# A change to a kernel

A Trainium2 kernel in raw Bass. Each change is traced through the code before it is run; then its result is given, and at the end why.

## The inputs

From the reference program:

~~~python
kernel_name = 'mk_metaformer_d4_conv_nchw512_r4_8f98a1'
~~~

The reference program's inputs, by name, type and shape:

~~~text
x: float32 [2, 128, 48, 48]
L0_conv_gn_w: float32 [128]
L0_conv_gn_b: float32 [128]
L0_conv_qkv_w: float32 [384, 128, 3, 3]
L0_conv_qkv_b: float32 [384]
L0_conv_scale: float32 [8]
L0_conv_out_w: float32 [128, 128, 3, 3]
L0_conv_out_b: float32 [128]
L0_ffn_gate_w: float32 [128, 8]
L0_ffn_w1: float32 [8, 128, 512]
L0_ffn_b1: float32 [8, 512]
L0_ffn_w2: float32 [8, 512, 128]
L0_ffn_b2: float32 [8, 128]
L0_ffn_ln_g: float32 [128]
L0_ffn_ln_b: float32 [128]
L1_conv_Wq: float32 [16, 128]
L1_conv_bq: float32 [16]
L1_conv_Wk: float32 [16, 128]
L1_conv_bk: float32 [16]
L1_conv_Wv: float32 [128, 128]
L1_conv_bv: float32 [128]
L1_ffn_Wr: float32 [128, 8]
L1_ffn_br: float32 [8]
L1_ffn_W1: float32 [8, 128, 512]
L1_ffn_b1: float32 [8, 512]
L1_ffn_W2: float32 [8, 512, 128]
L1_ffn_b2: float32 [8, 128]
L2_conv_conv_w: float32 [32, 128, 1, 1]
L2_conv_conv_b: float32 [32]
L2_conv_conv_k_w: float32 [1, 2, 1, 1]
L2_conv_conv_k_b: float32 [1]
L2_conv_conv_k2_w: float32 [1, 2, 1, 1]
L2_conv_conv_k2_b: float32 [1]
L2_conv_conv_kernel_w: float32 [25, 1, 1, 1]
L2_conv_conv_kernel_b: float32 [25]
L2_conv_conv_kernel2_w: float32 [9, 1, 1, 1]
L2_conv_conv_kernel2_b: float32 [9]
L2_conv_adap_bias: float32 [32]
L2_conv_atrous_bias: float32 [32]
L2_conv_fuse_w: float32 [128, 64, 1, 1]
L2_conv_fuse_b: float32 [128]
L2_ffn_weight: float32 [128, 128]
L2_ffn_bias: float32 [128]
L3_conv_dw_w: float32 [128, 1, 3, 3]
L3_conv_dw_b: float32 [128]
L3_conv_bn1_g: float32 [128]
L3_conv_bn1_b: float32 [128]
L3_conv_bn1_m: float32 [128]
L3_conv_bn1_v: float32 [128]
L3_conv_pw_w: float32 [128, 128, 1, 1]
L3_conv_pw_b: float32 [128]
L3_conv_bn2_g: float32 [128]
L3_conv_bn2_b: float32 [128]
L3_conv_bn2_m: float32 [128]
L3_conv_bn2_v: float32 [128]
L3_ffn_router_w: float32 [128, 8]
L3_ffn_w1: float32 [8, 128, 256]
L3_ffn_w2: float32 [8, 256, 128]
L3_ffn_w3: float32 [8, 128, 256]
~~~

## The kernel

This version passes the check below. Parts that the changes do not touch are left out, as marked.

~~~python
import concourse.bass as bass
from concourse import mybir
from concourse.alu_op_type import AluOpType as ALU
from contextlib import ExitStack
F32 = mybir.dt.float32
F32R = mybir.dt.float32r
BF16 = mybir.dt.bfloat16
I32 = mybir.dt.int32
ACT = mybir.ActivationFunctionType
AX = mybir.AxisListType
ds = bass.ds
B, C, H, W = 2, 128, 48, 48
ROWS = B * H
TR = 8
T = TR * W
NT = ROWS // TR
TB = H // TR
NTOK = ROWS * W
NC = NTOK // 128
CH = T // 128
PW = W + 2
PF = W + 4
NH, DH = 8, 16
E = 8
QY, QX = 3, 8
WY, WX = QY + 6, QX + 6
KEYS = WY * WX
NQ = QY * QX
SPI = H // QY
NBLK = W // QX
HG = NH // 2
# ... lines 32 to 35 left out
PARTS = 2
JUDGED = C + E
TILES = {top: (top * (NTOK // PARTS) + E * 127) // 128 for top in (1, 2)}
# ... lines 39 to 48 left out
class Params:
    def __init__(self, columns):
        self.at, n = {}, 0
        for name, width in columns:
            self.at[name] = (n, width)
            n += width
        self.width = n
    def __getitem__(self, name):
        return self.at[name]
PARAMS = Params([
# ... lines 59 to 61 left out
    ("gn_w", 1), ("gn_b", 1), ("qkv_b", 3), ("scale", NH), ("out_b", 1), ("ln_g", 1), ("ln_b", 1),
# ... lines 63 to 72 left out
class Stage:
    def __init__(self, nc, name):
        self.nc, self.name, self.sems, self.ctx = nc, name, [], ExitStack()
    def sb(self, name, shape, dt=F32):
        return self.ctx.enter_context(self.nc.sbuf_tensor(f"{self.name}_{name}", shape, dt))
    def ps(self, name, shape=(128, 512), dt=F32):
        return self.ctx.enter_context(self.nc.psum_tensor(f"{self.name}_{name}", list(shape), dt))
    def sem(self, name):
        s = self.nc.alloc_semaphore(f"{self.name}_{name}")
        self.sems.append(s)
        return s
# ... lines 84 to 90 left out
def rows48(ap):
    return ap.rearrange("p (r w) -> p r w", w=W)
# ... lines 93 to 96 left out
def tile(tensor, t):
    return tensor[:, ds(t * TR, TR), :]
def layer_norm(nc, P, name, X, eps, out, loads=()):
    HELD = 4
    with Stage(nc, name) as s:
# ... lines 102 to 108 left out
        rows_turned, copied, measured, step, root_in, root_out, scale_ready = map(
            s.sem, ("rows_turned", "copied", "measured", "step", "root_in", "root_out", "scale_ready"))
        normed_by_dve, normed_by_act, turned_back, stored = map(s.sem, ("normed_by_dve", "normed_by_act", "turned_back", "stored"))
        by_dve, by_act = range(CH - 1), range(CH - 1, CH)
        with nc.Block() as block:
            @block.sync
            def _(sp):
                for target, source, arrived in loads:
                    sp.dma_start(target, source).then_inc(arrived, 16)
            @block.tensor
            def _(pe):
                for t in range(NT):
# ... lines 121 to 125 left out
                for t in range(NT):
# ... lines 127 to 134 left out
            def _(act):
                act.preload_act_table(ACT.Sqrt)
                for t in range(NT):
# ... lines 138 to 143 left out
                for t in range(NT + LAG):
                    if t < NT:
# ... lines 146 to 152 left out
                    if k >= 0:
                        act.wait_ge(turned_back, k + 1)
                        act.activation(out[:, k * TR:(k + 1) * TR, :], rows48(back[k % HELD][:, 0:T]), ACT.Copy).then_inc(stored, 1)
            @block.vector
            def _(dve):
                link = Chain(dve, step)
                for t in range(NT):
# ... lines 160 to 174 left out
                for t in range(NT):
# ... lines 176 to 188 left out
def group_norm(nc, P, XN, high, low, full, weights, weights_high, weights_low, weights_loaded, tables, tables_rounded, tables_loaded, clears, cleared):
    with Stage(nc, "gn") as s:
# ... lines 191 to 197 left out
        step, moments_ready, grouped_ready, inv_ready, rstd_ready, affine_ready, weights_split, second_ready = map(
            s.sem, ("step", "moments_ready", "grouped_ready", "inv_ready", "rstd_ready", "affine_ready", "weights_split", "second_ready"))
        side_rounded = s.sem("side_rounded")
        def inside(image, b):
            return image[:, b * PW + 1:b * PW + 1 + H, 1:1 + W]
        with nc.Block() as block:
            @block.sync
            def _(sp):
                for target, source in clears:
                    sp.dma_start(target, source).then_inc(cleared, 16)
            @block.gpsimd
            def _(pool):
# ... lines 210 to 216 left out
                for rounded, given in zip(tables_rounded, tables):
                    last = pool.tensor_copy(rounded[0:1 + QY + QX, :, :], given[:, :, :])
                last.then_inc(side_rounded, 1)
                pool.wait_ge(side_rounded, 2)
                pool.tensor_scalar(tables_rounded[1][0:1, :, :], P("scale", rows=1).rearrange("p (h a) -> p h a", a=1)
                                   .broadcast_to([1, NH, NQ]), -1.0, None, ALU.mult)
# ... lines 223 to 225 left out
            def _(dve):
                link = Chain(dve, step)
                for b in range(B):
                    for t in range(TB):
                        last = dve.bn_stats(stats[:, b, t, :], XN[:, b * H + t * TR:b * H + (t + 1) * TR, :].rearrange("p r w -> p (r w)"))
# ... lines 231 to 258 left out
            def _(act):
                act.wait_ge(weights_loaded, 32)
                act.activation(weights_high, weights, ACT.Copy).then_inc(weights_split, 1)
                act.wait_ge(inv_ready, 1)
                act.activation(rstd[:, :], inv[:, :], ACT.Sqrt).then_inc(rstd_ready, 1)
                act.wait_ge(affine_ready, 1)
                act.activation(full[:, H:2 * H, :], XN[:, H:2 * H, :], ACT.Identity, bias=shift[:, 1:2], scale=gain[:, 1:2])
                act.activation(inside(high, 1), XN[:, H:2 * H, :], ACT.Identity, bias=shift[:, 1:2], scale=gain[:, 1:2]).then_inc(second_ready, 1)
def attention_layer(nc, P, high, low, wqkv_high, wqkv_low, wout, masks, query_side, V, Q, K, X):
    STRIPS = B * SPI
# ... lines 269 to 280 stand in the diff
        probs = [s.sb(f"probs{u}", [KEYS, 2, 2, HG * NQ]) for u in range(2)]
        columns = [s.sb(f"columns{u}", [KEYS, 2, 2, VA]) for u in range(2)]
        inv = [s.sb(f"inv{u}", [HG * NQ, 4]) for u in range(2)]
        own = [s.sb(f"own{u}", [HG * NQ, 4, HG]) for u in range(2)]
        normed = [s.sb(f"normed{u}", [HG * NQ, 2, C]) for u in range(2)]
        strip = [s.sb(f"strip{k}", [128, QY, W]) for k in range(2)]
        scores = [s.ps(f"scores{u}") for u in range(2)]
        turned_v = [s.ps(f"turned_v{u}") for u in range(2)]
        mixed = [s.ps(f"mixed{u}") for u in range(2)]
        turned_o = [s.ps(f"turned_o{u}") for u in range(2)]
        conv = [mixed[0], mixed[1], turned_o[0]]
        lengths = [turned_o[1], turned_v[1]]
        wout_high, wout_low = wqkv_high[:, :, 0:C], wqkv_low[:, :, 0:C]
        conv_ready, conv_used, skipped, step = map(s.sem, ("conv_ready", "conv_used", "skipped", "step"))
# ... lines 295 to 302 stand in the diff
            s.sem, ("scored", "exped", "v_turned", "v_ready", "mixed_ready", "sums_inverted", "own_ready", "normed_ready",
                    "o_turned", "o_stored", "strip_rounded", "strip_split"))
        out_ready, out_used = map(s.sem, ("out_ready", "out_used"))
        images = (Q, K, V)
        taps = lambda w_high, w_low: [(tap, w, x) for tap in range(9) for w, x in ((w_high, high), (w_high, low), (w_low, high))]
        into, out_of = taps(wqkv_high, wqkv_low), taps(wout_high, wout_low)
        HALF = 14
        def rows_of(t):
            return slice(t * TR, (t + 1) * TR)
        def corner(n):
            k = n // UPS
            return min(max(k % SPI * QY - 3, 0), H - WY) + k // SPI * H
        def last_tile(n):
            return (corner(n) + WY - 1) // TR
        def windows(image, n):
            at = n % UPS * 2
            first, second = (min(max(bx * QX - 3, 0), W - WX) for bx in (at, at + 1))
# ... lines 320 to 322 left out
            return buffer.rearrange("p g (y x) -> p g y x", x=WX)
        def strip_of(image, k):
            return image[:, k * QY:(k + 1) * QY, :].rearrange("p y x -> p (y x)")
        def variant(n, g):
            k, bx = n // UPS % SPI, n % UPS * 2 + g
            return ((k > 0) + (k == SPI - 1)) * 3 + (bx > 0) + (bx == NBLK - 1)
        def padded_rows(image, k):
            row = k // SPI * PW + k % SPI * QY + 1
            return image[:, row:row + QY, 1:1 + W]
        with nc.Block() as block:
# ... lines 333 to 346 stand in the diff
                    pool.tensor_tensor(X[:, rows_of(t), :], X[:, rows_of(t), :], V[:, rows_of(t), :], ALU.add).then_inc(skipped, 1)
                def split_queries(k):
                    pool.wait_ge(parts_rounded, k + 1)
                    pool.tensor_tensor(parts[k % 2][:, 1, :], strip_of(Q, k), parts[k % 2][:, 0, :], ALU.subtract).then_inc(parts_split, 1)
                def stage(n):
                    u = n % HELD
                    pool.wait_ge(keys_rounded, n + 1)
                    pool.tensor_tensor(held(keys[u][:, 1, :, :]), windows(K, n), held(keys[u][:, 0, :, :]), ALU.subtract).then_inc(keys_split, 1)
                    if n >= HELD:
                        pool.wait_ge(v_turned, n - HELD + 1)
                    pool.wait_ge(conv_used, last_tile(n) * 3 + 3)
                    pool.tensor_copy(held(values[u][:, :, :]), windows(V, n)).then_inc(values_staged, 1)
                def split_strip(k):
                    pool.wait_ge(strip_rounded, k + 1)
                    pool.tensor_tensor(padded_rows(low, k), strip[k % 2][:, :, :], padded_rows(high, k), ALU.subtract).then_inc(strip_split, 1)
                for t in range(NT):
                    add_skip(t)
                pool.memset(queries[1][:, :, :, :].bitcast(F32), 0.0).then_inc(zeroed[1], 1)
                for u in range(2):
# ... lines 366 to 374 stand in the diff
                    stage(n)
                    k = n // UPS
                    if n % UPS == 0 and k <= 9:
                        pool.wait_ge(weights_rounded, 1)
                        pool.tensor_tensor(wout_low[:, k - 1, :], wout[:, k - 1, :], wout_high[:, k - 1, :], ALU.subtract).then_inc(weights_split, 1)
                    if n % UPS == 1 and k + 1 < STRIPS:
                        split_queries(k + 1)
                    if n % UPS == 1 and k >= 2:
                        split_strip(k - 2)
# ... lines 384 to 386 left out
            def _(pe):
                def convolve(t, c, first, last):
                    b, i = t // TB, t % TB
                    for k in range(first, last):
                        tap, w, x = into[k]
                        row = b * PW + i * TR + tap // 3
                        done = pe.matmul(rows48(conv[c][:, 0:T]), w[:, tap, c * C:(c + 1) * C], x[:, row:row + TR, tap % 3:tap % 3 + W],
                                         start=k == 0, stop=k == len(into) - 1)
                    return done
                def sum_heads(m, t):
                    pe.wait_ge(squared[m], t + 1)
                    if t > 0:
                        pe.wait_ge(inv_ready[m], t)
                    pe.matmul(lengths[m][:, 0:T], P("same_head"), squares[m][:, :, :].rearrange("p r w -> p (r w)"), start=True, stop=True).then_inc(summed[m], 1)
# ... lines 401 to 407 stand in the diff
                    for g in range(2):
# ... lines 409 to 415 stand in the diff
                    last.then_inc(scored, 1)
                def turn_values(n):
                    u = n % 2
                    pe.wait_ge(values_staged, n + 1)
                    if n >= 2:
                        pe.wait_ge(v_ready, n - 1)
                    elif n == 1:
                        pe.wait_ge(inv_ready[1], NT)
                    for g in range(2):
                        last = pe.transpose(turned_v[u][0:KEYS, g * C:(g + 1) * C], values[n % HELD][:, g, :], P("identity"))
                    last.then_inc(v_turned, 1)
                def weigh(n):
# ... lines 428 to 432 left out
                    else:
                        pe.wait_ge(conv_used, NT * 3)
# ... lines 435 to 439 left out
                def turn(n):
# ... lines 441 to 444 left out
                    for g in range(2):
                        target = turned_o[u][:, 0:2 * HG * NQ].rearrange("c (r g x) -> c r g x", g=2, x=QX)[:, :, g, :]
                        last = pe.transpose(target, normed[u][:, g, :], P("identity", rows=HG * NQ, width=HG * NQ))
                    last.then_inc(o_turned, 1)
                def convolve_out(t):
                    b, i = t // TB, t % TB
                    pe.wait_ge(strip_split, b * SPI + min(i * TR + TR, H - 1) // QY + 1)
                    if t >= 2:
                        pe.wait_ge(out_used, t - 1)
                    for k, (tap, w, x) in enumerate(out_of):
                        row = b * PW + i * TR + tap // 3
                        last = pe.matmul(rows48(scores[t % 2][:, 0:T]), w[:, tap, :], x[:, row:row + TR, tap % 3:tap % 3 + W],
                                         start=k == 0, stop=k == len(out_of) - 1)
                    last.then_inc(out_ready, 1)
                for t in range(NT):
# ... lines 460 to 476 left out
                for t in range(NT):
                    convolve_out(t)
            @block.scalar
            def _(act):
                act.preload_act_table(ACT.Sqrt)
                def evacuate(t, c):
                    act.wait_ge(conv_ready, t * 3 + c + 1)
                    act.activation(images[c][:, rows_of(t), :], rows48(conv[c][:, 0:T]), ACT.Identity, bias=P("qkv_b", first=c, width=1)).then_inc(conv_used, 1)
                def root(m, t):
                    act.wait_ge(inv_ready[m], t + 1)
                    act.activation(squares[m][:, :, :], factor[m][:, :, :], ACT.Sqrt, scale=P("channel_scale")).then_inc(factor_ready[m], 1)
# ... lines 488 to 494 stand in the diff
                    act.activation(padded_rows(high, k), strip[k % 2][:, :, :], ACT.Copy).then_inc(strip_rounded, 1)
                for t in range(NT):
                    evacuate(t, 0)
                    if t == NT - 2:
                        for k in range(2):
                            round_queries(k)
                    evacuate(t, 1)
                    root(0, t)
                    act.wait_ge(skipped, t + 1)
# ... lines 504 to 507 left out
                for n in range(UNITS):
                    u, k = n % 2, n // UPS
                    act.wait_ge(scored, n + 1)
                    if n >= 2:
                        act.wait_ge(mixed_ready, n - 1)
                    act.activation(probs[u][:, :, :, :].rearrange("k g p q -> k (g p q)"), scores[u][0:KEYS, 0:2 * NH * NQ], ACT.Exp).then_inc(exped, 1)
# ... lines 514 to 518 left out
                    if n % UPS == 0 and k + 2 < STRIPS:
                        round_queries(k + 2)
                    if n % UPS == 2 and k >= 1:
# ... lines 522 to 524 left out
            def _(dve):
                link = Chain(dve, step)
                def square(m, t):
                    dve.wait_ge(conv_used, t * 3 + m + 1)
                    dve.tensor_tensor(squares[m][:, :, :], images[m][:, rows_of(t), :], images[m][:, rows_of(t), :], ALU.mult).then_inc(squared[m], 1)
                def invert(m, t):
                    dve.wait_ge(summed[m], t + 1)
                    link(dve.tensor_scalar(factor[m][:, :, :], rows48(lengths[m][:, 0:T]), 1e-6, None, ALU.add))
                    dve.reciprocal(factor[m][:, :, :], factor[m][:, :, :]).then_inc(inv_ready[m], 1)
                def scale(m, t):
                    dve.wait_ge(factor_ready[m], t + 1)
                    dve.tensor_tensor(images[m][:, rows_of(t), :], images[m][:, rows_of(t), :], squares[m][:, :, :], ALU.mult).then_inc(scaled[m], 1)
                def round_keys(n):
                    dve.wait_ge(scaled[1], last_tile(n) + 1)
                    if n >= HELD:
                        dve.wait_ge(scored, n - HELD + 1)
# ... lines 541 to 555 left out
                def gather(n):
                    u, k = n % 2, n // UPS
                    dve.wait_ge(o_turned, n + 1)
                    if n % UPS == 0 and k >= 2:
                        dve.wait_ge(strip_split, k - 1)
                    at = n % UPS * 2 * QX
                    dve.tensor_reduce(strip[k % 2][:, :, at:at + 2 * QX],
                                      turned_o[u][:, 0:2 * HG * NQ].rearrange("c (h y x) -> c y x h", h=HG, y=QY), AX.X, ALU.add).then_inc(o_stored, 1)
                for t in range(NT):
# ... lines 565 to 568 left out
                    if t == NT - 3:
                        dve.memset(queries[0][:, :, :, :].bitcast(F32), 0.0).then_inc(zeroed[0], 1)
                    if t == NT - 2:
# ... lines 572 to 582 left out
                for t in range(NT):
# ... lines 584 to 597 left out
def mixture(nc, P, name, X, room, eps, judge, bias, top, renormalise, w_in, w_out, b2, act_func, weights_loaded, loads, slots, slots_cleared, results,
            earlier, ones, second=None, gated_unit=False):
    G = GROUP
    NP = NC // PARTS
    TP = NP // CH
# ... lines 603 to 607 left out
    SENT = 1.3 * NP * top
    COST = 1.45 if gated_unit else 1.95
    norm_at = [26.0 * b for b in range(PARTS)]
    sent_at = [24.0 + SENT * b for b in range(PARTS)]
    expert_at = [26.0 + SENT + max(SENT, tiles * COST) * b for b in range(PARTS)]
    weights_at = [max(norm_at[b] + 22, min(norm_at[-1] + 25, expert_at[0] - 7)) + b * 0.5 for b in range(PARTS)]
    fetched_at = [at + tiles * COST + 6.0 for at in expert_at]
    FETCH = [(tiles - 4) * COST] * (PARTS - 1) + [SENT]
    MOVES = NP * top
    with Stage(nc, name) as s:
        both = range(PARTS)
# ... lines 619 to 650 left out
        rows_turned, rows_copied, x_turned_ready, xg_ready, own_ready, pre_ready, gate_ready, h_ready, out_ready, y_ready, back_turned, added = map(
            s.sem, ("rows_turned", "rows_copied", "x_turned_ready", "xg_ready", "own_ready", "pre_ready", "gate_ready", "h_ready",
                    "out_ready", "y_ready", "back_turned", "added"))
        measured, root_in, root_out, scale_ready, tokens_ready, kept_ready, picked, ranked, slots_ready, codes_ready, exp_in, exp_out, landed, mixing, step = (
            [s.sem(f"{n}{b}") for b in both] for n in (
                "measured", "root_in", "root_out", "scale_ready", "tokens_ready", "kept_ready", "picked", "ranked", "slots_ready",
                "codes_ready", "exp_in", "exp_out", "landed", "mixing", "step"))
        folded, biased, w_scaled, table_loaded = map(s.sem, ("folded", "biased", "w_scaled", "table_loaded"))
        x_loaded = [s.sem(f"x_loaded{u}") for u in range(XIN)]
        stored = [s.sem(f"stored{u}") for u in range(2)]
        fetched = [[s.sem(f"fetched{b}{i}") for i in range(TP)] for b in both]
# ... lines 662 to 682 left out
        with nc.Block() as block:
            @block.tensor
            def _(pe):
                def part(b):
                    for t in range(TP):
                        yield norm_at[b] + t
                        n = b * TP + t
# ... lines 690 to 696 left out
                    yield norm_at[b] + 18
                    pe.wait_ge(rows_copied, (b + 1) * TP)
# ... lines 699 to 705 left out
                    for r in range(-2, tiles + 2):
                        yield expert_at[b] + r * COST
# ... lines 708 to 724 left out
                        if 0 <= r - 2 < tiles:
                            if r == 2:
                                pe.wait_ge(codes_ready[b], 1)
                            load(r - 2)
                            pe.wait_ge(h_ready, n - 2 + 1)
                            if n >= 4:
                                pe.wait_ge(y_ready, n - 4 + 1)
                            e = expert(r - 2)
                            for c in range(HC):
                                last = pe.matmul(out[n % 2][:, 0:C], h[(n - 2) % HELD][:, c * 128:(c + 1) * 128],
# ... lines 735 to 741 stand in the diff
                        if n >= 2:
                            pe.wait_ge(added, n - 1)
                        if top == 2:
                            pe.wait_ge(mixing[b], 2 * i + 2)
                        else:
                            pe.wait_ge(fetched[b][i], 16 * CH)
                        for j in range(CH):
                            last = pe.transpose(turned[n % 2][:, j * C:(j + 1) * C], tokens[b][:, i * CH + j, :], P("identity"))
                        last.then_inc(back_turned, 1)
                def fold():
                    yield expert_at[0] - 12
# ... lines 753 to 758 left out
                weave(*[part(b) for b in both], *([fold()] if second else []))
            @block.scalar
            def _(act):
                def part(b):
                    if b == 0:
                        act.preload_act_table(ACT.Sqrt)
                    for t in range(TP):
                        yield norm_at[b] + t + 0.5
                        n = b * TP + t
                        act.wait_ge(rows_turned, n + 1)
                        act.activation(rows[b][:, t * CH:(t + 1) * CH, :].rearrange("p n c -> p (n c)"), turned[n % 2][:, 0:CH * JUDGED], ACT.Copy).then_inc(rows_copied, 1)
                    yield norm_at[b] + 8
# ... lines 771 to 773 left out
                    for j in range(NP):
                        yield norm_at[b] + 11 + 0.3 * j
# ... lines 776 to 781 left out
                    if second:
                        yield norm_at[b] + 17
                        act.wait_ge(tokens_ready[b], TP)
# ... lines 785 to 788 left out
                    if top == 2:
                        yield weights_at[b]
# ... lines 791 to 794 left out
                    if b == 0:
                        yield expert_at[0] - 5
                        act.preload_act_table(act_func)
                    for r in range(-2, tiles + 3):
                        yield expert_at[b] + r * COST + 0.1
# ... lines 800 to 824 left out
                def fold():
                    yield expert_at[0] - 9
# ... lines 827 to 829 left out
                weave(*[part(b) for b in both], *([fold()] if second else []))
            @block.vector
            def _(dve):
                def part(b):
                    link = Chain(dve, step[b])
                    dve.memset(counted[b][:, NP, :], 0.0)
                    for t in range(TP):
                        yield norm_at[b] + t + 1
                        dve.wait_ge(rows_copied, b * TP + t + 1)
# ... lines 839 to 841 left out
                    yield norm_at[b] + 7
# ... lines 843 to 865 left out
                    yield norm_at[b] + 11
# ... lines 867 to 887 left out
                    yield norm_at[b] + 19
# ... lines 889 to 900 left out
                    yield norm_at[b] + 24
# ... lines 902 to 912 left out
                    if top == 2:
                        yield weights_at[b] + 3
# ... lines 915 to 923 left out
                    for r in range(-2, tiles + 2):
                        yield expert_at[b] + r * COST + 0.2
# ... lines 926 to 952 left out
                    for i in range(TP + 1):
                        yield fetched_at[b] + (i + 1) * FETCH[b] / TP + 3
                        if i < TP and top == 2:
# ... lines 956 to 969 left out
                        if i >= 1:
                            n = b * TP + i - 1
                            dve.wait_ge(back_turned, n + 1)
                            dve.tensor_tensor(tile(X, n), tile(X, n), rows48(turned[n % 2][:, 0:T]), ALU.add).then_inc(added, 1)
                def fold():
                    yield expert_at[0] - 5
# ... lines 976 to 978 left out
                weave(*[part(b) for b in both], *([fold()] if second else []))
            @block.gpsimd
            def _(pool):
                def part(b):
                    yield sent_at[b]
# ... lines 984 to 995 left out
                    yield fetched_at[b]
# ... lines 997 to 1000 left out
                    for n in range(NP):
                        for k in range(top):
                            if b < PARTS - 1:
# ... lines 1004 to 1006 left out
                weave(*[part(b) for b in both])
            @block.sync
            def _(sp):
                def fetch(b):
                    for i in range(groups):
                        yield expert_at[b] + max((i - 2) * G, i * 0.1 - 2) * COST
                        g = b * groups + i
                        if i == 0:
                            sp.wait_ge(landed[b], 16 * NP * top)
                        if g >= XIN:
                            sp.wait_ge(x_turned_ready, until(g - XIN))
                        sp.dma_start(x_in[g % XIN][:, :, :], of_group(slots[b], i)).then_inc(x_loaded[g % XIN], 16)
                def store(b):
                    for i in range(groups):
                        yield expert_at[b] + (i + 1) * G * COST + 5
                        g = b * groups + i
                        sp.wait_ge(y_ready, until(g))
                        sp.dma_start(of_group(results[b], i), y[g % 2][:, :, :]).then_inc(stored[g % 2], 16)
                for target, source, arrived in loads:
                    sp.dma_start(target, source).then_inc(arrived, 16)
                weave(*[program(b) for b in both for program in (fetch, store)])
def attention(nc, P, XN, X):
    KEYS = H * W
# ... lines 1030 to 1039 left out
    with Stage(nc, "at") as s:
# ... lines 1041 to 1043 left out
        with ExitStack() as first:
            proj = [first.enter_context(nc.psum_tensor(f"at_proj{m}", [128, 512], F32)) for m in range(2)]
            values = [first.enter_context(nc.psum_tensor(f"at_values{u}", [128, 512], F32)) for u in range(2)]
            projected, copied, proj_used, valued, values_used = map(s.sem, ("projected", "copied", "proj_used", "valued", "values_used"))
            with nc.Block() as block:
                @block.tensor
                def _(pe):
                    for t in range(NT):
                        for m, weights in enumerate(("wq", "wk")):
                            if t:
                                pe.wait_ge(proj_used, 2 * t - 1 + m)
                            pe.matmul(rows48(proj[m][0:128, 0:T]), P(weights), XN[:, t * TR:(t + 1) * TR, :], start=True, stop=True).then_inc(projected, 1)
# ... lines 1056 to 1061 left out
                def _(act):
                    for t in range(NT):
# ... lines 1064 to 1070 left out
                def _(dve):
                    dve.memset(v[:, :, C:VC], 1.0)
                    for t in range(NT):
# ... lines 1074 to 1092 left out
        q_staged, sampled_ready, sampled_used, peaks_ready, peaks_turned, peaks_staged, scored, exped, mixed_ready, normed_ready, mix_turned, added, step = map(
            s.sem, ("q_staged", "sampled_ready", "sampled_used", "peaks_ready", "peaks_turned", "peaks_staged", "scored", "exped",
                    "mixed_ready", "normed_ready", "mix_turned", "added", "step"))
        peak_step, inv_ready = s.sem("peak_step"), s.sem("inv_ready")
# ... lines 1097 to 1103 left out
        with nc.Block() as block:
            @block.gpsimd
            def _(pool):
                pool.tensor_copy(staged[0][:, :], q[:, 0:T]).then_inc(q_staged, 1)
                def stage(g, u, b, after):
                    if after is not None:
                        pool.wait_ge(scored, g * KC + SCORES)
# ... lines 1111 to 1113 left out
            def _(pe):
# ... lines 1115 to 1142 left out
                def body(g, u, b, after):
                    pe.wait_ge(peaks_staged, g + 1)
                    for n in range(KC):
                        pe.wait_ge(exped, g * KC + n + 1)
                        pe.matmul(scores[n % SCORES][:, 0:T], k[:, (b * KC + n) * 128:(b * KC + n + 1) * 128], staged[u][:, :],
                                  start=True, stop=True).then_inc(scored, 1)
# ... lines 1149 to 1158 left out
                pe.sem_inc(scored, SCORES)
# ... lines 1160 to 1166 left out
            def _(act):
                act.preload_act_table(ACT.Exp)
                act.sem_inc(exped, SCORES)
                def body(g, u, b, after):
                    for n in range(KC):
                        act.wait_ge(scored, g * KC + n + 1 + SCORES)
# ... lines 1173 to 1230 left out
def dynamic_conv(nc, P, XN, X):
    TAPS = 10
    CM = 32
    with Stage(nc, "dc") as s:
# ... lines 1235 to 1246 left out
        kernels_ready, part_ready, f_rounded, f_split, rounded, split = map(
            s.sem, ("kernels_ready", "part_ready", "f_rounded", "f_split", "rounded", "split"))
        zeroed, step, mean_ready, g_pre, g_ready, bias_pre, pre_ready, act_taken, dve_taken, filters_ready, conv_ready, conv_used = map(
            s.sem, ("zeroed", "step", "mean_ready", "g_pre", "g_ready", "bias_pre", "pre_ready", "act_taken", "dve_taken",
                    "filters_ready", "conv_ready", "conv_used"))
        def copy_of_f(t, j):
            b, i = t // TB, t % TB
            row = b * PF + i * TR + 2
            first = 1 if j == 3 else 0
            return F[j * CM:(j + 1) * CM, row:row + TR, first + 2 - j:2 - j + W], first
        with nc.Block() as block:
            @block.gpsimd
            def _(pool):
                pool.memset(F[:, :, :], 0.0).then_inc(zeroed, 1)
# ... lines 1261 to 1265 left out
            def _(pe):
                for t in range(NT):
# ... lines 1268 to 1270 left out
                    pe.matmul(rows48(pre[t % 2][:, 0:T]), P("conv_w"), XN[:, t * TR:(t + 1) * TR, :], start=True, stop=True).then_inc(pre_ready, 1)
# ... lines 1272 to 1275 left out
                for b in range(B):
                    pe.wait_ge(f_split, b + 1)
                    pe.wait_ge(split, b + 1)
                    with pe.Fori(0, TB // 2) as i:
                        for u in range(2):
# ... lines 1281 to 1284 left out
                            for k, (tap, w, x) in enumerate(products):
                                last = pe.matmul(rows48(conv[u][:, 0:T]), w[:, b, tap, :],
                                                 x[:, ds(i * (2 * TR) + (b * PF + u * TR + tap % 5), TR), 4 * (tap // 5):4 * (tap // 5) + W],
# ... lines 1288 to 1290 left out
            def _(act):
                act.preload_act_table(ACT.Relu)
                act.wait_ge(zeroed, 1)
                for t in range(NT):
                    act.wait_ge(pre_ready, t + 1)
                    for j in range(2):
                        target, first = copy_of_f(t, j)
                        last = act.activation(target, rows48(pre[t % 2][j * CM:(j + 1) * CM, 0:T])[:, :, first:W], ACT.Relu,
# ... lines 1299 to 1302 left out
                act.wait_ge(dve_taken, NT)
                act.wait_ge(act_taken, NT)
# ... lines 1305 to 1313 left out
            def _(dve):
# ... lines 1315 to 1318 left out
                dve.tensor_scalar(mean[:, :], sums[:, :], 1.0 / (H * W), None, ALU.mult).then_inc(mean_ready, 1)
                dve.wait_ge(zeroed, 1)
                for t in range(NT):
                    dve.wait_ge(pre_ready, t + 1)
                    for j in range(2, 4):
                        target, first = copy_of_f(t, j)
                        last = dve.tensor_scalar(target, rows48(pre[t % 2][j * CM:(j + 1) * CM, 0:T])[:, :, first:W],
# ... lines 1326 to 1349 left out
                with dve.Fori(0, NT // 2) as i:
# ... lines 1351 to 1354 left out
def quantised(nc, P, U, X):
    with Stage(nc, "qf") as s:
        sums, totals = s.sb("sums", [128, 2]), s.sb("totals", [128, 2])
        shifted, sign, weight = (s.sb(n, [128, C]) for n in ("shifted", "sign", "weight"))
        y = [s.sb(f"y{u}", [128, TR, W]) for u in range(2)]
        level = [s.sb(f"level{u}", [128, TR, W]) for u in range(2)]
        sums_ps = s.ps("sums_ps")
        product = [s.ps(f"product{u}") for u in range(2)]
        step, sums_ready, totals_ready, shifted_ready, sign_ready, weight_ready, product_ready, y_ready, y_used, rounding = map(
            s.sem, ("step", "sums_ready", "totals_ready", "shifted_ready", "sign_ready", "weight_ready", "product_ready", "y_ready", "y_used", "rounding"))
        with nc.Block() as block:
            @block.tensor
            def _(pe):
# ... lines 1368 to 1370 left out
                with pe.Fori(0, NT // 2) as i:
# ... lines 1372 to 1376 left out
            def _(act):
# ... lines 1378 to 1381 left out
                with act.Fori(0, NT // 2) as i:
# ... lines 1383 to 1388 left out
            def _(dve):
# ... lines 1390 to 1401 left out
                with dve.Fori(0, NT // 2) as i:
# ... lines 1403 to 1423 left out
def pruned(nc, P, XN, X):
    with Stage(nc, "pr") as s:
        XP = s.sb("xp", [128, B * PW, PW])
        acc = s.sb("acc", [128, H, W])
        H1 = s.sb("h1", [128, ROWS, W])
# ... lines 1429 to 1433 left out
        zeroed, step, padded, inv_ready, root_ready, affine, diagonal_ready, conv_ready, conv_used, acc_ready, h1_ready = map(
            s.sem, ("zeroed", "step", "padded", "inv_ready", "root_ready", "affine", "diagonal_ready", "conv_ready", "conv_used", "acc_ready", "h1_ready"))
        weight_ready, mixed_ready = map(s.sem, ("weight_ready", "mixed_ready"))
        image = lambda tensor, b: tensor[:, b * H:(b + 1) * H, :]
        with nc.Block() as block:
            @block.gpsimd
            def _(pool):
                pool.memset(XP[:, :, :], 0.0).then_inc(zeroed, 1)
            @block.tensor
            def _(pe):
                pe.wait_ge(diagonal_ready, 1)
                pe.wait_ge(padded, 2)
                with pe.Fori(0, TB // 2) as i:
                    for u in range(2):
                        pe.wait_ge(conv_used, i * 2 + (u + 1))
                        for tap in range(9):
                            last = pe.matmul(rows48(conv[u][:, 0:T]), diagonal[:, tap, :],
                                             XP[:, ds(i * (2 * TR) + (PW + u * TR + tap // 3), TR), tap % 3:tap % 3 + W], start=tap == 0, stop=tap == 8)
# ... lines 1452 to 1459 left out
            def _(act):
                act.preload_act_table(ACT.Sqrt)
                act.sem_inc(conv_used, FREE)
                act.wait_ge(zeroed, 1)
                for b in range(B):
                    act.activation(XP[:, b * PW + 1:b * PW + 1 + H, 1:1 + W], image(XN, b), ACT.Copy).then_inc(padded, 1)
# ... lines 1466 to 1474 left out
                with act.Fori(0, NT // 2) as i:
# ... lines 1476 to 1479 left out
            def _(dve):
# ... lines 1481 to 1495 left out
                link(dve.tensor_scalar(acc[:, :, :], XP[:, 0:H, 0:W], P("dw_w", width=1), None, ALU.mult))
                for tap in range(1, 9):
                    done = dve.scalar_tensor_tensor(acc[:, :, :], XP[:, tap // 3:tap // 3 + H, tap % 3:tap % 3 + W], P("dw_w", first=tap, width=1),
# ... lines 1499 to 1515 left out
def build(nc, x, params, masks, query_side, wqkv_in, wout_in, w1_0, w2_0, b2_0, w1_1, w2_1, b2_1, w13_3, w2_3, out):
    IN, OUT, BESIDE = E * (512 + 4), E * 512, E * C
    slots, results = ([nc.dram_tensor(f"{n}{b}", (SLOTS[2] * 128, C), F32, kind="Internal").ap() for b in range(PARTS)] for n in ("slots", "results"))
    with ExitStack() as ctx:
        sb = lambda name, shape, dt=F32: ctx.enter_context(nc.sbuf_tensor(name, shape, dt))
        X = sb("X", [128, ROWS, W])
        U = sb("U", [128, ROWS, W])
# ... lines 1523 to 1529 left out
        def P(name, rows=128, first=0, width=None):
            at, w = PARAMS[name]
            return params_sb[0:rows, at + first:at + first + (width or w - first)]
        def images(tensor):
            return tensor[:, :, :].rearrange("p (b r) w -> p b (r w)", b=B)
        with Stage(nc, "given") as s:
            parts = s.sb("parts", [128, 4, E])
            sums = s.ps("sums")
            params_loaded, parts_ready, summed = map(s.sem, ("params_loaded", "parts_ready", "summed"))
            with nc.Block() as block:
                @block.sync
                def _(sp):
                    sp.dma_start(params_sb[:, :], params).then_inc(params_loaded, 16)
                    sp.dma_start(images(X), x.rearrange("b c h w -> c b (h w)")).then_inc(loaded, 16)
                    sp.wait_ge(loaded, 16)
                @block.tensor
                def _(pe):
                    pe.wait_ge(parts_ready, 1)
                    pe.matmul(sums[:, 0:4 * E], P("ones"), parts[:, :, :].rearrange("p k e -> p (k e)"), start=True, stop=True).then_inc(summed, 1)
                @block.vector
                def _(dve):
                    dve.memset(zeros[:, :], 0.0)
                    dve.wait_ge(params_loaded, 16)
                    dve.tensor_copy(parts[:, 1, :], P("gate_1"))
                    dve.tensor_copy(parts[:, 2, :], P("gate_3"))
                    dve.tensor_scalar(parts[:, 0, :], P("gate_0"), P("ln_g"), None, ALU.mult)
                    dve.tensor_scalar(parts[:, 3, :], P("gate_0"), P("ln_b"), None, ALU.mult).then_inc(parts_ready, 1)
# ... lines 1557 to 1563 left out
                    for k, layer in enumerate((0, 1, 3)):
                        dve.scalar_tensor_tensor(judge[layer][:, C:JUDGED], sums[:, k * E:(k + 1) * E], -1.0 / C, parts[:, k, :], ALU.mult, ALU.add)
        with ExitStack() as layer:
            lsb = lambda name, shape, dt=F32, side="left": layer.enter_context(nc.sbuf_tensor(name, shape, dt, side=side))
# ... lines 1568 to 1570 left out
            query_side_sb = lsb("query_side_sb", [128, NH, NQ], F32R)
            high, low, wqkv_high, wqkv_low = (lsb(name, shape, F32R) for name, shape in (
                ("high", [128, B * PW, PW]), ("low", [128, B * PW, PW]), ("wqkv_high", [128, 9, 3 * C]), ("wqkv_low", [128, 9, 3 * C])))
            with ExitStack() as given:
                wqkv, masks_in, side_in, full = (given.enter_context(nc.sbuf_tensor(name, shape, F32, side="right")) for name, shape in (
                    ("wqkv", [128, 27 * C]), ("masks_in", [1 + QY + QX, 9, KEYS]), ("side_in", [1 + QY + QX, NH, NQ]), ("full", [128, ROWS, W])))
                layer_norm(nc, P, "ln0", X, 1e-6, U, loads=[(wqkv[:, :], wqkv_in, conv_loaded), (flat(wout), wout_in, conv_loaded),
                                                            (masks_in[:, :, :], masks, masks_loaded), (side_in[:, :, :], query_side, masks_loaded)])
                group_norm(nc, P, U, high, low, full, wqkv[:, :], flat(wqkv_high), flat(wqkv_low), conv_loaded,
                           (masks_in, side_in), (masks_sb, query_side_sb), masks_loaded,
                           [(slots[b].rearrange("(a p) c -> p a c", p=128), zeros[:, :].rearrange("p (a c) -> p a c", a=1).broadcast_to([128, SLOTS[2], C]))
                            for b in range(PARTS)], slots_cleared)
            Q, K = (lsb(n, [128, ROWS, W], F32, side="right") for n in ("Q", "K"))
            attention_layer(nc, P, high, low, wqkv_high, wqkv_low, wout, masks_sb, query_side_sb, U, Q, K, X)
        in_a, out_a, beside_a = sb("in_a", [128, IN]), sb("out_a", [128, OUT]), sb("beside_a", [128, BESIDE])
        with ExitStack() as until_3:
            in_b, out_b, beside_b = (until_3.enter_context(nc.sbuf_tensor(n, [128, width], F32)) for n, width in (
                ("in_b", IN), ("out_b", OUT), ("beside_b", BESIDE)))
            mixture(nc, P, "m1", X, U, 1e-5, judge[0], router_bias[:, :], 2, False, in_a[:, :], out_a, beside_a, ACT.Gelu, (loaded_0, 48),
                    [(in_a[:, :], w1_0, loaded_0), (out_a[:, :], w2_0, loaded_0), (beside_a[:, :], b2_0, loaded_0),
                     (in_b[:, :], w1_1, loaded_1), (out_b[:, :], w2_1, loaded_1), (beside_b[:, :], b2_1, loaded_1)],
                    slots, (slots_cleared, 16 * PARTS), results, earlier, ones, second=1e-5)
            layer_norm(nc, P, "ln2", X, 1e-6, U)
            attention(nc, P, U, X)
            mixture(nc, P, "m3", X, U, 1e-5, judge[1], P("br"), 1, False, in_b[:, :], out_b, beside_b, ACT.Gelu, (loaded_1, 48),
                    [(in_a[:, 0:OUT], w13_3, loaded_3), (out_a[:, 0:OUT // 2], w2_3, loaded_3)],
                    slots, (slots_cleared, 16 * PARTS), results, earlier, ones)
# ... lines 1598 to 1603 left out
        mixture(nc, P, "m7", X, U, 1e-5, judge[3], None, 2, True, in_a[:, 0:OUT], out_a, None, ACT.Silu, (loaded_3, 32), [],
                slots, (slots_cleared, 16 * PARTS), results, earlier, ones, gated_unit=True)
        with Stage(nc, "store") as s:
            stored = s.sem("stored")
            with nc.Block() as block:
                @block.sync
                def _(sp):
                    sp.dma_start(out.rearrange("b c h w -> c b (h w)"), images(X)).then_inc(stored, 16)
                    sp.wait_ge(stored, 16)
def _pack(given):
# ... lines 1614 to 1625 left out
    def below(a, *at):
        out = np.zeros((128, np.asarray(a).reshape(np.shape(a)[0], -1).shape[1]), f)
        for row in at:
# ... lines 1629 to 1676 left out
    for n in (1, 2):
        for part in "gbmv":
            values[f"bn{n}_{part}"] = column(g[f"L3_conv_bn{n}_{part}"])
    packed = np.zeros((128, PARAMS.width), f)
    for name, (at, width) in PARAMS.at.items():
        packed[:, at:at + width] = np.asarray(values[name])
    return packed
def _window_masks():
# ... lines 1685 to 1694 left out
    rows, columns = outside(H, QY, WY), outside(W, QX, WX)
    keys = np.zeros((1 + QY + QX, 3, 3, WY, WX), np.float32)
    keys[0] = 1
    keys[1:1 + QY] = rows.transpose(1, 0, 2)[:, :, None, :, None]
    keys[1 + QY:] = columns.transpose(1, 0, 2)[:, None, :, None, :]
    queries = np.zeros((1 + QY + QX, NH, QY, QX), np.float32)
    for y in range(QY):
        queries[1 + y, :, y, :] = 1
    for x in range(QX):
        queries[1 + QY + x, :, :, x] = 1
    return (keys.reshape(1 + QY + QX, 9, KEYS), queries.reshape(1 + QY + QX, NH, NQ))
# ... lines 1706 to 1738 left out
~~~

## The check

Each version is built for the chip and then run in the instruction-level simulator with its race detector on. The run must end, and the outputs must be finite and agree with the reference within bounds. A version can fail by a data race, a semaphore race, a deadlock, NaN or inf, wrong values, a read of memory that it has not written, or a refusal by the build. The simulator fills memory that was never written with NaN and refuses most reads of bytes that still belong to an earlier tile. The race detector takes semaphore waits and drains, with what follows from them, as order. Queue order serves between TensorE's matmuls and transposes, except in the row-tile case below; on another engine it does not order a compute instruction's write after an earlier compute instruction's read, whatever the distance. It also counts as data races, when nothing orders them, two engines on one PSUM bank and 32-partition quadrant, reads included; two matmuls from different row tiles of one tiling mode into one bank and quadrant; and two Pool instructions in which different Q7 cores both read or both write the same 16 partitions, the cores being counted from each operand's start partition. A wait on an engine's compute instruction covers its earlier compute instructions. Most reads of SBUF or PSUM bytes last written under another tensor's name are refused, padding included.

## Change 1, to the kernel above

~~~diff
--- before.py
+++ after.py
@@ -269,12 +269,10 @@
     UPS = NBLK // 2
     UNITS = STRIPS * UPS
     HELD = 3
-    QS = 3
     with Stage(nc, "l0") as s:
-        with ExitStack() as released:
-            squares = [released.enter_context(nc.sbuf_tensor(f"l0_squares{m}", [128, TR, W], F32)) for m in range(2)]
-            factor = [released.enter_context(nc.sbuf_tensor(f"l0_factor{m}", [128, TR, W], F32)) for m in range(2)]
-        queries = [s.sb(f"queries{k}", [128, NH, 2, QY * W], F32R) for k in reversed(range(QS))][::-1]
+        squares = [s.sb(f"squares{m}", [128, TR, W]) for m in range(2)]
+        factor = [s.sb(f"factor{m}", [128, TR, W]) for m in range(2)]
+        queries = [s.sb(f"queries{k}", [128, 2, NH, QY * W], F32R) for k in range(2)]
         parts = [s.sb(f"parts{k}", [128, 2, QY * W], F32R) for k in range(2)]
         keys = [s.sb(f"keys{u}", [128, 2, 2, KEYS], F32R) for u in range(HELD)]
         values = [s.sb(f"values{u}", [128, 2, KEYS]) for u in range(HELD)]
@@ -295,8 +293,8 @@
         squared, summed, inv_ready, factor_ready, scaled = (
             [s.sem(f"{n}{m}") for m in range(2)] for n in ("squared", "summed", "inv_ready", "factor_ready", "scaled"))
         prepared, weights_rounded, weights_split = map(s.sem, ("prepared", "weights_rounded", "weights_split"))
-        zeroed = [s.sem(f"zeroed{k}") for k in range(QS)]
-        queries_loaded = [s.sem(f"queries_loaded{k}") for k in range(QS)]
+        zeroed = [s.sem(f"zeroed{k}") for k in range(2)]
+        queries_loaded = [s.sem(f"queries_loaded{k}") for k in range(2)]
         parts_rounded, parts_split, keys_rounded, keys_split, values_staged = map(
             s.sem, ("parts_rounded", "parts_split", "keys_rounded", "keys_split", "values_staged"))
         scored, exped, v_turned, v_ready, mixed_ready, sums_inverted, own_ready, normed_ready, o_turned, o_stored, strip_rounded, strip_split = map(
@@ -333,14 +331,14 @@
             @block.sync
             def _(sp):
                 for k in range(STRIPS):
-                    if k < QS:
+                    if k < 2:
                         sp.wait_ge(zeroed[k], 1)
                     else:
-                        sp.wait_ge(scored, (k - QS + 1) * UPS)
+                        sp.wait_ge(scored, (k - 1) * UPS)
                     sp.wait_ge(parts_split, k + 1)
                     for h in range(NH):
                         part = slice(h * DH, (h + 1) * DH)
-                        sp.dma_start(queries[k % QS][part, h, :, :].bitcast(F32), parts[k % 2][part, :, :].bitcast(F32)).then_inc(queries_loaded[k % QS], 16)
+                        sp.dma_start(queries[k % 2][part, :, h, :].bitcast(F32), parts[k % 2][part, :, :].bitcast(F32)).then_inc(queries_loaded[k % 2], 16)
             @block.gpsimd
             def _(pool):
                 def add_skip(t):
@@ -366,9 +364,6 @@
                     pool.memset(columns[u][:, :, :, :], 1.0).then_inc(prepared, 1)
                 for k in range(2):
                     split_queries(k)
-                for m in range(2):
-                    pool.wait_ge(scaled[m], NT)
-                pool.memset(queries[QS - 1][:, :, :, :].bitcast(F32), 0.0).then_inc(zeroed[QS - 1], 1)
                 for n in range(HELD):
                     stage(n)
                 for n in range(HELD, UNITS):
@@ -401,7 +396,7 @@
                 def score(n):
                     u, k = n % 2, n // UPS
                     if n % UPS == 0:
-                        pe.wait_ge(queries_loaded[k % QS], (k // QS + 1) * 16 * NH)
+                        pe.wait_ge(queries_loaded[k % 2], (k // 2 + 1) * 16 * NH)
                     pe.wait_ge(keys_split, n + 1)
                     if n >= 2:
                         pe.wait_ge(exped, n - 1)
@@ -409,7 +404,7 @@
                         at = n % UPS * 2 + g
                         target = scores[u][0:KEYS, g * NH * NQ:(g + 1) * NH * NQ]
                         def of(l):
-                            return queries[k % QS][:, :, l, :].rearrange("p h (y x) -> p h y x", x=W)[:, :, :, at * QX:(at + 1) * QX]
+                            return queries[k % 2][:, l, :, :].rearrange("p h (y x) -> p h y x", x=W)[:, :, :, at * QX:(at + 1) * QX]
                         pe.matmul(target, masks[:, variant(n, g), :], query_side[:, :, :].rearrange("f h q -> f (h q)"), start=True, stop=False)
                         for i, (lk, lq) in enumerate(((0, 0), (0, 1), (1, 0))):
                             last = pe.matmul(target, keys[n % HELD][:, lk, g, :], of(lq), start=False, stop=i == 2)
@@ -488,7 +483,7 @@
                 def round_queries(k):
                     act.wait_ge(scaled[0], (k * QY + QY - 1) // TR + 1)
                     if k >= 2:
-                        act.wait_ge(queries_loaded[(k - 2) % QS], ((k - 2) // QS + 1) * 16 * NH)
+                        act.wait_ge(queries_loaded[k % 2], k // 2 * 16 * NH)
                     act.activation(parts[k % 2][:, 0, :], strip_of(Q, k), ACT.Copy).then_inc(parts_rounded, 1)
                 def round_strip(k):
                     act.wait_ge(o_stored, (k + 1) * UPS)
@@ -735,7 +730,7 @@
                                                  w_out[:, ds(e * (HC * C) + c * C, C)], start=c == 0, stop=c == HC - 1)
                             last.then_inc(out_ready, 1)
                     for i in range(TP):
-                        yield fetched_at[b] + (i + 1) * FETCH[b] / TP + 4
+                        yield fetched_at[b] + (i + 1) * FETCH[b] / TP + (4 if b == PARTS - 1 else 8)
                         n = b * TP + i
                         if i == 0:
                             pe.wait_ge(slots_ready[PARTS - 1], top)
~~~

### Trace

1. Hunks in order.
- H1: `QS` goes; `squares` and `factor` become stage-long `s.sb` tensors; `queries` becomes two buffers of shape `[128, 2, NH, QY * W]`.
- H2: `zeroed` and `queries_loaded` shrink to two each.
- H3: SP waits on `zeroed[k]` for k < 2, else `scored >= (k - 1) * UPS`; the DMA target is `queries[k % 2][part, :, h, :]`.
- H4: Pool loses the `scaled[m] >= NT` waits and the memset of `queries[2]`.
- H5: PE waits `queries_loaded[k % 2] >= (k // 2 + 1) * 128`.
- H6: `of(l)` reads `[:, l, :, :]`.
- H7: `round_queries` waits `queries_loaded[k % 2] >= k // 2 * 128`.
- H8: in `mixture`, the weave key of PE's back-transposes is +8 for b = 0 and +4 for b = 1.

2. Constants and space. SPI = 16, STRIPS = 32, NBLK = 6, UPS = 3, UNITS = 96, NT = 12. One `queries` buffer is 2·8·144·4 = 9216 B. Before: three buffers, 27648 B, laid over the released `squares` and `factor` (4 × 1536 = 6144 B). After: 18432 + 6144 = 24576 B. The peak falls by 3072 B. No tensor now shares bytes with `squares` or `factor`.

3. First writes. `queries[0]` is zeroed whole by DVE at `t == NT - 3`, which increments `zeroed[0]`. `queries[1]` is zeroed whole by Pool, which increments `zeroed[1]`. SP waits for each before its first DMA, and PE's read follows those DMAs through `queries_loaded`. The off-diagonal head blocks therefore hold zeros written under the right name.

4. Layout. The DMA source `parts[..][part, :, :]` is [16, 2, 144]. The target `[part, :, h, :]` is [16, 2, 144] with a step of 8·144 elements inside the partition, and the last dim stays contiguous. `of(l)` takes `[:, l, :, :]` = [128, 8, 144], rearranged to h y x and sliced to 8 columns: 192 columns in order h, y, x, matching `target` of width NH·NQ = 192. Part l and head h land where they are read. The steps 144, 48 and 1 are small and stay within the row.

5. Reuse of `queries[k % 2]`. Strip k overwrites strip k − 2, read by `score(n)` for n up to (k − 1)·3 − 1. For k = 2, `scored >= 3` covers units 0 to 2. For k = 17, 48 covers units up to 47, the last of strip 15. For k = 31, 90 covers strip 29. `scored` rides on the last matmul of each score, and the Trainium skill page "TensorE: Matmul & The Clock Gate" states that matmuls start and end in program order. The write after read is closed by that wait.

6. Counts on `queries_loaded`. Each strip adds 8·16 = 128. PE waits 128 on [0] for k = 0, 128 on [1] for k = 1, 256 on [0] for k = 2, and 2048 on [1] for k = 31. Could strip k + 2's increments fill PE's wait? They issue only after `scored >= (k + 1) * 3`, which follows that wait. ACT in `round_queries(k)` waits k // 2 · 128 on [k % 2], which is strip k − 2's total: 128 for k = 2 and 3, 1920 for k = 31. The next increments there belong to strip k and need `parts_split >= k + 1`, which follows `parts_rounded` from this same call. Both waits are unambiguous. Pool's rewrite of `parts[k % 2][:, 1, :]` follows ACT's wait through `parts_rounded`.

7. Cycle in the attention loop? `score(3k)` needs strip k's DMAs, which need `scored >= 3k − 3` and `split_queries(k)`. Pool issues that at n = 3k − 2, after `stage(3k − 2)`, which needs `round_keys` (`scored >= 3k − 4`) and `v_turned >= 3k − 4`. ACT issues `round_queries(k)` at n = 3k − 6. Every one depends on units before 3k, so the new SP wait closes no cycle.

8. Removed Pool waits. They served the memset over the aliased bytes; did they order anything else? `stage(n)` reads K windows after `keys_rounded`, and `round_keys` waits `scaled[1] >= last_tile(n) + 1`. It reads V after `conv_used >= last_tile(n) * 3 + 3`. `split_queries` reads Q after `parts_rounded`, and ACT waited on `scaled[0]` for that strip. `split_strip(k − 2)` writes `low`, and the weight split writes `wout_low`, which aliases `wqkv_low`; the input convolution reads both. The first weight split is at n = 3, after `stage(3)` waits `keys_rounded >= 4`. That requires `scored >= 1`. The PE lines that place the scores relative to the convolution loop (460 to 476) are left out. The split also waits on `weights_rounded`, raised by a write of `wout_high` that must itself follow the convolution's reads, because it aliases `wqkv_high`. `split_strip(0)` waits `strip_rounded`, which follows `o_stored`, then `o_turned` and the first `weigh`, whose printed `pe.wait_ge(conv_used, NT * 3)` covers all convolutions. No printed access loses its order.

9. H8, order on PE. NC = 36, NP = 18, TP = 6. The body of `weave` is left out; the keys give the merge order. For top = 2: TILES = (4608 + 1016) // 128 = 43, SENT = 46.8, COST = 1.95, tiles·COST = 83.85. Then expert_at = [72.8, 156.65], fetched_at = [162.65, 246.5], FETCH[0] = 76.05. Part 0's transposes fall at 183.3, 196.0, … 246.7 (i = 5). Part 1's expert loop ends at r = 44, key 242.45; its first transpose is at 246.5 + 7.8 + 4 = 258.3. With COST = 1.45: fetched_at = [141.15, 203.5], part 0's last key is 141.15 + 56.55 + 8 = 205.7, part 1's first 215.3. For top = 1: tiles = 25, fetched_at = [104.15, 152.9], part 0's last is 153.1, part 1's first 160.8. `back_turned` still counts n = 0 to 11 in order.

10. H8, cycle with DVE? DVE adds tile i at its step i + 1, key base + (i + 2)·FETCH/6 + 3, waiting `back_turned >= n + 1`. PE's key is base + (i + 1)·FETCH/6 + 8. The gap is FETCH/6 − 5: 7.7 (top 2), 4.4 (gated), 1.8 (top 1, FETCH = 40.95). PE's expert steps ahead of the transpose need DVE expert steps of the same or earlier round, key +0.2, below DVE's add in all three cases. The narrowest, top 1, leaves 1.6. Conversely, PE's transpose waits on `added >= n − 1` and `mixing`, from DVE keys 5 earlier, whose own dependencies sit earlier on PE. Lines 708 to 724, 926 to 952 and 956 to 969 are left out.

11. H8, banks. `turned[n % 2]` is rewritten only after `added >= n − 1`, and DVE reads it after `back_turned`. Neither wait moved, and the later key only delays part 0's writes past more expert steps.

12. Weighing. Counts, layout and first writes agree, and space shrinks. The riskiest new access is the DMA into `queries[k % 2]` over strip k − 2, closed by `sp.wait_ge(scored, (k - 1) * UPS)`. The remaining doubt lies in the unseen lines around the removed Pool waits and the top = 1 weave margin. The forecast is a pass.

Verdict before the run: it passes the check (chance of passing: 85 in 100).

### Result

The version passed the check. It also gave the right result on a Trainium2 chip.

## Why change 1 passed

A near version failed with a data race:

~~~text
RaceCondition: Single-core race (core 0)
WRITE(l0_queries2) without proper synchronization with prior op READ(l0_squares1) which is DVE instruction #191, but this WRITE is only synchronized with DVE instructions through #190.
Prior Instruction I-6299 : DVE TensorTensor wait:S[l0_factor_ready1]>=10 out=[dt.float32@K_set+3456:[[4608, 128], [1, 384]]] in=[dt.float32@K_set+3456:[[4608, 128], [1, 384]], dt.float32@l0_squares1_set:[[384, 128], [1, 384]]] op=AluOpType.mult  update:S[l0_scaled1]++1
Current Instruction I-891 :  PL Memset out=[dt.float32@l0_queries2_set:[[2304, 128], [1, 2304]]] mode=Const constant=0  update:S[l0_zeroed2]++1
~~~

From that version to this one (the hunks that bear on the fault; 6 others are left out):

~~~diff
--- before.py
+++ after.py
@@ -270,10 +270,8 @@
     UNITS = STRIPS * UPS
     HELD = 3
-    QS = 3
     with Stage(nc, "l0") as s:
-        with ExitStack() as released:
-            squares = [released.enter_context(nc.sbuf_tensor(f"l0_squares{m}", [128, TR, W], F32)) for m in range(2)]
-            factor = [released.enter_context(nc.sbuf_tensor(f"l0_factor{m}", [128, TR, W], F32)) for m in range(2)]
-        queries = [s.sb(f"queries{k}", [128, NH, 2, QY * W], F32R) for k in reversed(range(QS))][::-1]
+        squares = [s.sb(f"squares{m}", [128, TR, W]) for m in range(2)]
+        factor = [s.sb(f"factor{m}", [128, TR, W]) for m in range(2)]
+        queries = [s.sb(f"queries{k}", [128, 2, NH, QY * W], F32R) for k in range(2)]
         parts = [s.sb(f"parts{k}", [128, 2, QY * W], F32R) for k in range(2)]
         keys = [s.sb(f"keys{u}", [128, 2, 2, KEYS], F32R) for u in range(HELD)]
@@ -367,5 +365,4 @@
                 for k in range(2):
                     split_queries(k)
-                pool.memset(queries[QS - 1][:, :, :, :].bitcast(F32), 0.0).then_inc(zeroed[QS - 1], 1)
                 for n in range(HELD):
                     stage(n)
~~~

The weak place is the storage of `squares` and `factor`. In the kernel before the change they are allocated under `released` and freed, and the third `queries` buffer takes their bytes. The message confirms the overlap: it pairs a write of `l0_queries2` with a read of `l0_squares1`.

The near version keeps that aliasing but has no wait in front of `pool.memset(queries[QS - 1][:, :, :, :].bitcast(F32), 0.0)`. I-891 is that memset. I-6299 is DVE's `scale(1, 9)`: it waits `factor_ready1 >= 10`, reads `squares[1]` and increments `scaled1`. Pool was ordered with DVE only through #190, one instruction short of that read at #191. In the first kernel, `pool.wait_ge(scaled[m], NT)` for both m protected the same memset.

The rule comes from the check and the message: a write over bytes that another engine reads needs a wait that covers the read, whatever the tensor names. The Trainium skill page "Trainium Architecture — The Big Picture" states that engines are ordered only by semaphores.

This version drops the waits and the hazard together. `squares = [s.sb(f"squares{m}", [128, TR, W]) for m in range(2)]` and the like line for `factor` keep those bytes for the whole stage, and the memset of `queries[QS - 1]` is gone.

The trace in hindsight. The forecast was right. Steps 2 and 8 decided it: no aliasing remains, so the removed Pool waits guarded a memset that no longer exists. The near version's message confirms that reading. Step 5 closed the two-buffer reuse with `sp.wait_ge(scored, (k - 1) * UPS)`.

One clause of step 10 is false. It puts the DVE work behind `added >= n − 1` at a key 5 earlier than PE's transpose. That wait is met by the add of tile n − 2, which DVE issues at its step i − 1, so the distance is FETCH/6 + 5; the 5 fits only DVE's step i. The slip understates the margin and leaves the step's conclusion standing.

Step 8 rested on left-out PE lines and inferred what raises `weights_rounded`. Steps 9 and 10 guessed that `weave` merges by key, took `tiles` as `TILES[top]`, and left the expert steps unseen. The pass settles both doubts of step 12: no race around the removed waits, and no deadlock from the later key.

To carry over. When waits in front of a memset or first write are removed, check whether the written tensor was allocated over released tensors that another engine still reads. The waits may go only if the aliasing or the write goes with them, or if other waits or drains, with what follows from them, cover those reads.
